# A change to a kernel

A Trainium2 kernel in raw Bass. Each change is traced through the code before it is run; then its result is given, and at the end why.

## The inputs

From the reference program:

~~~python
kernel_name = 'mk_lm_tower_d1_tok_ids1024_r4_347945'
~~~

The reference program's inputs, by name, type and shape:

~~~text
x: int32 [64, 256]
L0_tok_embed_table: float32 [32768, 256]
L0_attn_Wf: float32 [256, 256]
L0_attn_Wi: float32 [256, 256]
L0_attn_Wh: float32 [256, 256]
L0_ffn_fast_b: float32 [16, 16]
L0_ffn_w_fc: float32 [1024, 256]
L0_ffn_w_proj: float32 [256, 1024]
L0_ffn_u: float32 [1024, 16]
L0_ffn_v: float32 [16, 256]
L0_ffn_gate: float32 []
~~~

## The kernel

This version passes the check below. Parts that the changes do not touch are left out, as marked.

~~~python
from contextlib import ExitStack
import concourse.bass as bass
from concourse import mybir
ALU = mybir.AluOpType
ACT = mybir.ActivationFunctionType
AX = mybir.AxisListType.X
F32 = mybir.dt.float32
F16 = mybir.dt.float16
BF16 = mybir.dt.bfloat16
I32 = mybir.dt.int32
P = 128
SEQS, T = 64, 256
D = 256
V = 32768
HID = 1024
R = 16
CHUNK = 512
N = SEQS * T // CHUNK
TILES = CHUNK // P
KD = D // P
FC = HID // P
EPS = 1e-5
FMAX = 3.4028234663852886e38
EXPONENT = 0x7F800000
W_TOP = 2.0 ** 10
LOW_TOP = 2.0 ** 10
RELU_TOP = 2.0 ** 6
FIRST_LOOP, LAST_LOOP = 3, N - 4
def build(nc, ids, table, wf, wi, wh, fast_b, w_fc, w_proj, u, v, gate, out):
    ctx = ExitStack()
    with ctx:
        def sb(name, shape, dt=F32):
            return ctx.enter_context(nc.sbuf_tensor(name, shape, dt))
        def sem(name):
            return ctx.enter_context(nc.semaphore(name))
        ident = sb("ident", [P, P])
# ... lines 37 to 51 left out
        h0 = sb("h0", [P, 2, TILES, D])
# ... lines 53 to 76 left out
        w_raw = sb("w_raw", [P, 6, D])
        w_max = sb("w_max", [P, 6])
        w_pow = sb("w_pow", [P, 6], I32)
        w_inv = sb("w_inv", [P, 6])
        fc_raw = sb("fc_raw", [P, FC, D])
        fc_a = sb("fc_a", [P, FC, D])
        fc_b = sb("fc_b", [P, FC, D])
        fc_s = sb("fc_s", [P, 3, FC])
        fc_inv = sb("fc_inv", [P, FC])
        pj_raw = sb("pj_raw", [P, KD, HID])
        pj_a = sb("pj_a", [P, KD, HID])
        pj_s = sb("pj_s", [P, 3, KD])
        pj_b = sb("pj_b", [P, KD, P])
        u_raw = sb("u_raw", [P, FC, R])
        u_0 = sb("u_0", [P, FC, R])
        u_1 = sb("u_1", [P, FC, R])
        u_hi = sb("u_hi", [P, FC, R], F16)
        u_parts = sb("u_parts", [P, FC, 2, 2, 2, R])
        u_sum = sb("u_sum", [P, FC])
        u_max = sb("u_max", [P, FC])
        u_pow = sb("u_pow", [P, FC], I32)
        u_inv = sb("u_inv", [P, FC])
        bound = sb("bound", [P, FC])
        bound_1 = sb("bound_1", [P, 1])
        bound_b = sb("bound_b", [P, P])
        bound_2 = sb("bound_2", [P, 1])
# ... lines 103 to 119 left out
        turned = ctx.enter_context(nc.psum_tensor("turned", [P, 1024], F32))
        y_ps = ctx.enter_context(nc.psum_tensor("y_ps", [P, TILES, D], F32))
        bank = [ctx.enter_context(nc.psum_tensor(f"bank{k}", [P, CHUNK], F32)) for k in range(4)]
# ... lines 123 to 126 left out
        fc_area = [turned[:, 0:512], turned[:, 512:1024], y_half[0], turned[:, 0:512]]
# ... lines 128 to 130 left out
        dve_chain = sem("dve_chain")
        ids_turned, idx_ready, ids_masked = sem("ids_turned"), sem("idx_ready"), sem("ids_masked")
        w_scaled, w_turned, w_hi_ready, w_lo_ready = (sem(x) for x in ("w_scaled", "w_turned", "w_hi_ready", "w_lo_ready"))
        fb_turned, fb_ready, a_ready, a_copied, a_summed, a_rooted, a_scaled, a_turned, low_a_ready = (sem(x) for x in (
            "fb_turned", "fb_ready", "a_ready", "a_copied", "a_summed", "a_rooted", "a_scaled", "a_turned", "low_a_ready"))
        anorm_spread, bound_set, bound_spread, u_ready, u_turned, u_copied = (sem(x) for x in (
            "anorm_spread", "bound_set", "bound_spread", "u_ready", "u_turned", "u_copied"))
        abs_summed, fc_cut, pj_cut, scales_set = (sem(x) for x in ("abs_summed", "fc_cut", "pj_cut", "scales_set"))
        fc_ready, fc_turned, fc_copied, pj_ready, pj_turned, pj_copied, pj_spread = (sem(x) for x in (
            "fc_ready", "fc_turned", "fc_copied", "pj_ready", "pj_turned", "pj_copied", "pj_spread"))
        pool_passed, dve_passed = sem("pool_passed"), sem("dve_passed")
        raw_cleared = sem("raw_cleared")
        idx_set = sem("idx_set")
        gathered = [sem("gathered_even"), sem("gathered_odd")]
# ... lines 145 to 173 left out
        def wait(eng, s, count):
            if not isinstance(count, int) or count > 0:
                eng.wait_ge(s, count)
        def pass_on(eng, passed, n):
            if not isinstance(n, int):
                eng.sem_inc(passed, 1)
        def steps(eng, step):
            for n in range(FIRST_LOOP):
                step(n, n // 2, n % 2)
            with eng.Fori(0, (LAST_LOOP + 1 - FIRST_LOOP) // 2) as i:
                step(i * 2 + FIRST_LOOP, i + FIRST_LOOP // 2, FIRST_LOOP % 2)
                step(i * 2 + FIRST_LOOP + 1, i + (FIRST_LOOP + 1) // 2, (FIRST_LOOP + 1) % 2)
            for n in range(LAST_LOOP + 1, N + 1):
                step(n, n // 2, n % 2)
        def known_below(n, limit):
            return not isinstance(n, int) or n < limit
        block = ctx.enter_context(nc.Block())
        @block.sync
        def _(sp):
# ... lines 193 to 198 left out
            sp.dma_start(u_raw[:, :, :], u.rearrange("(g p) r -> p g r", p=P)).then_inc(low_in, 16)
            sp.dma_start(fc_raw[:, :, :], w_fc.rearrange("(g p) d -> p g d", p=P)).then_inc(fc_in, 16)
            sp.dma_start(pj_raw[:, :, :], w_proj.rearrange("(g p) f -> p g f", p=P)).then_inc(pj_in, 16)
            def step(n, h, par):
                if isinstance(n, int) and n == 0:
                    return
                m, even = n - 1, 1 - par
                first = sp.snap(m * CHUNK) if not isinstance(m, int) else m * CHUNK
                sp.wait_ge(out_ready, m + 1)
                sp.dma_start(out[bass.ds(first, CHUNK), :].rearrange("(j p) d -> p j d", p=P),
                             out_sb[:, even, :, :]).then_inc(stored[even], 16)
# ... lines 210 to 213 left out
        def _(pool):
            pool.memset(ident[:, :], 0.0).then_inc(blank_ready, 1)
            pool.memset(minus_half[:, :], -0.5).then_inc(consts_ready, 1)
            pool.memset(plus_half[:, :], 0.5).then_inc(consts_ready, 1)
            pool.memset(ones[:, :], 1.0).then_inc(consts_ready, 1)
            pool.wait_ge(blank_ready, 1)
            pool.affine_select(out=ident[:, :], in_=ident[:, :], compare_op=ALU.not_equal, fill=1.0, base=0,
                               pattern=[[-1, P]], channel_multiplier=1).then_inc(ident_ready, 1)
            def clear(c, par):
                wait(pool, raw_split, 2 * (c - 1))
                pass_on(pool, pool_passed, c)
                pool.memset(rows_raw[:, par, :, :], 0.0).then_inc(raw_cleared, 1)
            def gather(c, par):
                pool.tensor_copy(idx_now[:, par, :], idx_all[:, bass.ds(c * TILES, TILES)]).then_inc(idx_set, 1)
                pool.wait_ge(raw_cleared, c + 1)
                pool.wait_ge(idx_set, c + 1)
                pass_on(pool, pool_passed, c)
                for j in range(TILES):
                    pool.indirect_dma_start(
                        rows_raw[:, par, j, :], None, table,
                        bass.IndirectOffsetOnAxis(ap=idx_now[:, par, j:j + 1], axis=0),
                        bounds_check=V - 1, oob_is_err=False).then_inc(gathered[par], 16)
            def root(k, c):
                pool.wait_ge(moments_ready[k], TILES * (c + 1))
                pass_on(pool, pool_passed, c)
                pool.tensor_scalar(var_eps[k][:, :], moments[k][:, :, 1], EPS, None, ALU.add)\
                    .then_inc(var_ready[k], 1)
                pool.wait_ge(var_ready[k], c + 1)
                pool.tensor_tensor(rstd[k][:, :], var_eps[k][:, :], minus_half[:, :], ALU.pow)\
                    .then_inc(rstd_ready[k], 1)
# ... lines 244 to 246 left out
            pool.wait_ge(consts_ready, 3)
            gather(0, 0)
            gather(1, 1)
            root(0, 0)
            clear(2, 0)
            gather(2, 0)
            def subtract_fc():
                for g in range(FC):
                    pool.wait_ge(fc_cut, 2 * g + 2)
                    pool.tensor_tensor(fc_b[:, g, :], fc_b[:, g, :], fc_a[:, g, :], ALU.subtract)\
                        .then_inc(fc_ready, 1)
            def subtract_proj():
                for k in range(KD):
                    pool.wait_ge(pj_cut, 2 * k + 2)
                    pool.tensor_tensor(pj_raw[:, k, :], pj_raw[:, k, :], pj_a[:, k, :], ALU.subtract)\
                        .then_inc(pj_ready, 1)
            def step(n, h, par):
                m = n - 1
                if known_below(n, N - 1):
                    root(0, n + 1)
                if isinstance(n, int) and n == 0:
                    pool.wait_ge(a_summed, 1)
                    pool.tensor_tensor(a_norm[:, :], a_ss[:, :], plus_half[:, :], ALU.pow).then_inc(a_rooted, 1)
                if known_below(n, N):
                    for e in range(KD):
                        pool.wait_ge(cand_ready, 2 * n + e + 1)
                        wait(pool, scanned, 4 * (n - 1) + 2 * e + 2)
                        pool.wait_ge(gate_taken, 8 * n + 4 * e + 4)
                        pool.tensor_tensor(value[:, e, :], inp[:, e, :], cand[:, e, :], ALU.mult)\
                            .then_inc(value_ready, 1)
                        if isinstance(n, int) and n == 1:
                            (subtract_fc, subtract_proj)[e]()
                if isinstance(n, int) and n == 0:
                    root(1, n)
                if known_below(n, N - 3):
                    clear(n + 3, 1 - par)
                    gather(n + 3, 1 - par)
                if not isinstance(n, int) or 0 < n < N:
                    root(1, n)
                if not isinstance(n, int) or n > 0:
                    wait(pool, stored[1 - par], (h if par else h - 1) * 16)
                    pool.wait_ge(h1_ready, m + 1)
                    pool.wait_ge(y_scaled, m + 1)
                    pool.tensor_tensor(out_sb[:, 1 - par, :, :], y_sb[:, :, :], h1[:, 1 - par, :, :], ALU.add)\
                        .then_inc(out_ready, 1)
            steps(pool, step)
        @block.scalar
        def _(act):
# ... lines 295 to 299 left out
            for g in range(FC):
                act.activation(fc_a[:, g, :], fc_raw[:, g, :], ACT.Abs, accum_out=fc_s[:, 0, g:g + 1])\
                    .then_inc(abs_summed, 1)
            act.wait_ge(pj_in, 16)
            for k in range(KD):
                act.activation(pj_a[:, k, :], pj_raw[:, k, :], ACT.Abs, accum_out=pj_s[:, 0, k:k + 1])\
                    .then_inc(abs_summed, 1)
            def x_high(k, c):
                act.wait_ge(x_turned[k], c + 1)
                act.activation(x_hi[k][:, :, :], turned_cols, ACT.Copy).then_inc(x_hi_ready[k], 1)
            x_high(0, 0)
            def low_high(m):
                act.wait_ge(low_done, m + 1)
                wait(act, fc_done, FC * m)
                act.activation(low[:, :], bank[0][:, :], ACT.Copy).then_inc(low_hi_ready, 1)
            def copy_fc(b):
                k, g = divmod(4 * b, FC)
                act.wait_ge(fc_turned, b + 1)
                act.activation(fc_t[:, k, g * P:(g + 4) * P], fc_area[b], ACT.Copy).then_inc(fc_copied, 1)
            def copy_proj(b):
                act.wait_ge(pj_turned, b + 1)
                act.activation(proj_t[:, 2 * b:2 * b + 2, :], y_ps[:, 2 * (b % 2):2 * (b % 2) + 2, :], ACT.Copy)\
                    .then_inc(pj_copied, 1)
            def step(n, h, par):
                m = n - 1
                front = known_below(n, N)
                back = not isinstance(n, int) or n > 0
                def columns():
                    wait(act, fc_done, FC * m)
                    x_high(1, m)
# ... lines 330 to 386 left out
        def _(pe):
            pe.wait_ge(ident_ready, 1)
            pe.wait_ge(ids_masked, 1)
            pe.transpose(y_ps[:, 0, 0:P], ids_f[:, 3, :], ident[:, :]).then_inc(ids_turned, 1)
            pe.wait_ge(w_scaled, 1)
            for b in range(3):
                for q in range(4):
                    k, g = divmod(4 * b + q, 6)
                    ins = pe.transpose(bank[b][:, q * P:(q + 1) * P], w_raw[:, g, k * P:(k + 1) * P], ident[:, :])
                ins.then_inc(w_turned, 1)
            def low_rank_product(p):
                if p == 0:
                    pe.wait_ge(low_in, 64)
                    pe.transpose(y_ps[0:R, 2, 32:32 + R], fb_sb[:, :], ident[0:R, 0:R]).then_inc(fb_turned, 1)
                if p == 1:
                    pe.wait_ge(fb_ready, 1)
                    pe.matmul(y_ps[0:R, 1, :], fb_t[:, :], v_sb[:, :], start=True, stop=True).then_inc(a_ready, 1)
                if p == 5:
                    pe.wait_ge(a_scaled, 2)
                    for k in range(KD):
                        pe.transpose(y_ps[:, 2, 64 + k * R:64 + (k + 1) * R], a_sb[:, k * P:(k + 1) * P],
                                     ident[0:R, 0:R]).then_inc(a_turned, 1)
                    pe.matmul(y_ps[:, 2, 0:R], a_nb[:, :], ident[0:R, 0:R], start=True, stop=True)\
                        .then_inc(anorm_spread, 1)
            def turn(k, c):
                pe.wait_ge(normed_ready[k], TILES * (c + 1))
                for e in range(KD):
                    for j in range(TILES):
                        ins = pe.transpose(turned_cols[:, e, j * P:(j + 1) * P],
                                           normed[k][:, j, e * P:(e + 1) * P], ident[:, :])
                ins.then_inc(x_turned[k], 1)
            turn(0, 0)
            def turn_bound():
                pe.wait_ge(bound_set, 1)
                pe.transpose(y_ps[:, 2, P:D], bound_b[:, :], ident[:, :]).then_inc(bound_spread, 1)
            def spread_proj_scale():
                pe.wait_ge(scales_set, KD)
                for k in range(KD):
                    ins = pe.matmul(y_ps[:, 3, k * P:(k + 1) * P], pj_b[:, k, :], ident[:, :], start=True, stop=True)
                ins.then_inc(pj_spread, 1)
            def turn_fc(b):
                if b == 3:
                    pe.wait_ge(fc_copied, 1)
                for q in range(4):
                    k, g = divmod(4 * b + q, FC)
                    pe.wait_ge(fc_ready, g + 1)
                    ins = pe.transpose(fc_area[b][:, q * P:(q + 1) * P], fc_b[:, g, k * P:(k + 1) * P], ident[:, :])
                ins.then_inc(fc_turned, 1)
            def turn_u():
                pe.wait_ge(u_ready, 1)
                pe.wait_ge(fc_copied, 4)
                for b in range(2):
                    for q in range(4):
                        ins = pe.transpose(y_half[b][:, q * P:(q + 1) * P],
                                           u_parts[:, 4 * b + q, :, :, :, :].rearrange("p a b c r -> p (a b c r)"),
                                           ident[:, :])
                    ins.then_inc(u_turned, 1)
            def turn_proj(b):
                pe.wait_ge(pj_ready, KD)
                if b < 2:
                    pe.wait_ge(u_copied, 2)
                else:
                    pe.wait_ge(pj_copied, b - 1)
                for f in range(2):
                    for k in range(KD):
                        ins = pe.transpose(y_ps[:, 2 * (b % 2) + f, k * P:(k + 1) * P],
                                           pj_raw[:, k, (2 * b + f) * P:(2 * b + f + 1) * P], ident[:, :])
                ins.then_inc(pj_turned, 1)
            def low_rank(n, m, front):
                pe.wait_ge(x_hi_ready[1], m + 1)
                pe.wait_ge(x_lo_ready[1], m + 1)
                if isinstance(n, int) and n == 1:
                    pe.wait_ge(low_a_ready, 1)
                if front:
                    pe.wait_ge(gate_taken, 8 * n + 1)
                else:
                    pe.wait_ge(relu_ready, FC * (n - 2) + 6)
                for k in range(KD):
                    pe.matmul(bank[0][:, :], low_a[:, k, :], x_hi[1][:, k, :], start=(k == 0), stop=False)
                    ins = pe.matmul(bank[0][:, :], low_a[:, k, :], x_lo[1][:, k, :], start=False, stop=(k == KD - 1))
                ins.then_inc(low_done, 1)
            def step(n, h, par):
                m = n - 1
                front = known_below(n, N)
                back = not isinstance(n, int) or n > 0
                if front:
                    pe.wait_ge(x_hi_ready[0], n + 1)
                    pe.wait_ge(x_lo_ready[0], n + 1)
                    for p in range(6):
# ... lines 476 to 485 left out
                        for k in range(KD):
                            for w in (w_hi, w_lo):
                                for x in (x_hi, x_lo):
                                    ins = pe.matmul(bank[gate_bank[p]][:, :], w[:, k, q, :], x[0][:, k, :],
                                                    start=(k == 0 and w is w_hi and x is x_hi),
                                                    stop=(k == KD - 1 and w is w_lo and x is x_lo))
                        ins.then_inc(gate_done, 1)
                        if back and p == 1:
                            pe.wait_ge(h1_ready, n)
                            turn(1, m)
                        if back and p == 3:
                            low_rank(n, m, True)
                        if isinstance(n, int) and n == 0:
                            low_rank_product(p)
                elif back:
                    pe.wait_ge(h1_ready, n)
                    turn(1, m)
                    low_rank(n, m, False)
                if isinstance(n, int) and n == 0:
                    turn(0, 1)
                    turn_bound()
                    spread_proj_scale()
                if isinstance(n, int) and n == 1:
                    pe.wait_ge(x_hi_ready[1], 1)
                    pe.wait_ge(x_lo_ready[1], 1)
                    for b in range(4):
                        turn_fc(b)
                    turn_u()
                    pe.wait_ge(u_copied, 2)
                    pe.wait_ge(u_ready, 1)
                for f in range(FC):
                    if back:
                        if f == 1:
                            pe.wait_ge(low_ready, m + 1)
                            pe.wait_ge(low_hi_ready, m + 1)
                        elif f > 3:
                            pe.wait_ge(relu_ready, FC * m + f - 3)
                        elif front:
                            pe.wait_ge(gate_taken, 8 * n + (5, 0, 6, 8)[f])
                        else:
# ... lines 526 to 542 left out
                if front:
# ... lines 544 to 547 left out
                    for j in range(TILES):
                        for e in range(KD):
                            ins = pe.transpose(turned_rows[:, j, e * P:(e + 1) * P],
                                               hid[:, e, j * P:(j + 1) * P], ident[:, :])
                    ins.then_inc(hid_turned, 1)
                if back:
                    wait(pe, y_scaled, m)
                    if isinstance(n, int) and n == 1:
                        pe.wait_ge(pj_copied, 4)
                    for f in range(FC):
# ... lines 558 to 560 left out
                        for j in range(TILES):
                            for part in (sq_hi, sq_lo):
                                ins = pe.matmul(y_ps[:, j, :], part[:, f, j * P:(j + 1) * P], proj_t[:, f, :],
                                                start=(f == 0 and j % 2 == 0 and part is sq_hi),
                                                stop=(f == FC - 1 and part is sq_lo), skip_group_check=True)
                    ins.then_inc(y_done, 1)
            steps(pe, step)
        @block.vector
        def _(dve):
            chain = [0]
            def mark(ins):
                chain[0] += 1
                return ins.then_inc(dve_chain, 1)
            def settle():
                dve.wait_ge(dve_chain, chain[0])
# ... lines 576 to 587 left out
            settle()
            dve.tensor_scalar(ids_f[:, 3, :], ids_f[:, 1, :], float(V), None, ALU.add).then_inc(ids_masked, 1)
            dve.wait_ge(ids_turned, 1)
            dve.tensor_copy(idx_all[:, :], y_ps[:, 0, 0:P]).then_inc(idx_ready, 1)
# ... lines 592 to 605 left out
            dve.tensor_copy(w_max[:, 0:1], w_inv[:, 0:1]).then_inc(w_scaled, 1)
            def guard(c, wait_h, par):
                dve.wait_ge(gathered[par], wait_h)
                wait(dve, h0_ready, c)
                dve.tensor_scalar(rows_pos[:, :, :], rows_raw[:, par, :, :], 0.0, FMAX, ALU.max, ALU.min)\
                    .then_inc(raw_split, 1)
                dve.tensor_scalar(rows_neg[:, :, :], rows_raw[:, par, :, :], 0.0, -FMAX, ALU.min, ALU.max)\
                    .then_inc(raw_split, 1)
            def guard_sum(c, par):
                dve.wait_ge(raw_split, 2 * (c + 1))
                dve.tensor_tensor(h0[:, par, :, :], rows_pos[:, :, :], rows_neg[:, :, :], ALU.add).then_inc(h0_ready, 1)
            def measure(k, c, rows):
                for j in range(TILES):
                    dve.bn_stats(stats[k][:, j, :], rows[:, j, :]).then_inc(stats_ready[k], 1)
                dve.wait_ge(stats_ready[k], TILES * (c + 1))
                pass_on(dve, dve_passed, c)
                for j in range(TILES):
                    dve.bn_aggr(moments[k][:, j, :], stats[k][:, j, :]).then_inc(moments_ready[k], 1)
            def normalise(k, c, rows):
                dve.wait_ge(rstd_ready[k], c + 1)
                wait(dve, x_turned[k], c)
                for j in range(TILES):
                    dve.tensor_scalar(normed[k][:, j, :], rows[:, j, :], moments[k][:, j, 0:1],
                                      rstd[k][:, j:j + 1], ALU.subtract, ALU.mult).then_inc(normed_ready[k], 1)
            def x_low(k, c):
                dve.wait_ge(x_hi_ready[k], c + 1)
                dve.tensor_tensor(x_lo[k][:, :, :], turned_cols, x_hi[k][:, :, :], ALU.subtract)\
                    .then_inc(x_lo_ready[k], 1)
            def scale_low_rank():
                dve.wait_ge(a_rooted, 1)
                mark(dve.tensor_scalar(a_norm[:, :], a_norm[:, :], 2.0 ** -60, None, ALU.max))
                settle()
                mark(dve.tensor_scalar(a_pow[:, :], a_norm[:, :].bitcast(I32), EXPONENT, None, ALU.bitwise_and))
                settle()
                mark(dve.reciprocal(a_inv[:, :], a_pow[:, :].bitcast(F32)))
                settle()
                dve.wait_ge(consts_ready, 3)
                dve.wait_ge(a_copied, 1)
                dve.tensor_scalar(a_sb[:, :], a_sb[:, :], a_inv[:, :], LOW_TOP, ALU.mult, ALU.mult).then_inc(a_scaled, 1)
                dve.tensor_scalar(a_nb[:, :], ones[0:R, :], a_pow[:, :].bitcast(F32), None, ALU.mult).then_inc(a_scaled, 1)
            def split_low_rank():
                dve.wait_ge(a_turned, KD)
                a_cols = y_ps[:, 2, 64:64 + KD * R].rearrange("p (k r) -> p k r", k=KD)
                mark(dve.tensor_copy(a_hi[:, :, :], a_cols))
                settle()
                low_av = low_a[:, :, :].rearrange("p k (s a u r) -> p k s a u r", s=2, a=2, u=2)
                for s in range(2):
                    for q in range(2):
                        mark(dve.tensor_copy(low_av[:, :, s, 0, q, :], a_hi[:, :, :]))
                        mark(dve.tensor_tensor(low_av[:, :, s, 1, q, :], a_cols, a_hi[:, :, :], ALU.subtract))
                settle()
                dve.tensor_copy(a_nb[:, 0:1], a_inv[:, :]).then_inc(low_a_ready, 1)
            def over_rank(column):
                return column.unsqueeze(2).to_broadcast([P, FC, R])
            def prepare_scales():
                dve.wait_ge(abs_summed, FC + KD)
                mark(dve.tensor_scalar(fc_s[:, 0, :], fc_s[:, 0, :], 1 / D, 1e-5, ALU.mult, ALU.max))
                mark(dve.tensor_scalar(pj_s[:, 0, :], pj_s[:, 0, :], 1 / HID, 1e-5, ALU.mult, ALU.max))
                dve.wait_ge(anorm_spread, 1)
                dve.wait_ge(low_in, 64)
                mark(dve.scalar_tensor_tensor(u_0[:, :, :], u_raw[:, :, :], gate_sb[:, :],
                                              y_ps[:, 2, 0:R].unsqueeze(1).to_broadcast([P, FC, R]),
                                              ALU.mult, ALU.mult))
                settle()
                for q, half in ((1, 0.5), (2, -0.5)):
                    mark(dve.tensor_scalar(fc_s[:, q, :], fc_s[:, 0, :], half, None, ALU.mult))
                    mark(dve.tensor_scalar(pj_s[:, q, :], pj_s[:, 0, :], half, None, ALU.mult))
                mark(dve.reciprocal(fc_inv[:, :], fc_s[:, 0, :]))
                mark(dve.tensor_reduce(u_sum[:, :], u_0[:, :, :], AX, ALU.add, apply_absolute_value=True))
                settle()
                mark(dve.tensor_scalar(bound[:, :], u_sum[:, :], 32.0, None, ALU.mult))
                mark(dve.tensor_tensor(u_1[:, :, :], u_0[:, :, :], over_rank(fc_inv[:, :]), ALU.mult))
                settle()
                mark(dve.scalar_tensor_tensor(bound[:, :], fc_s[:, 0, :], 256.0, bound[:, :], ALU.mult, ALU.add))
                mark(dve.tensor_reduce(u_max[:, :], u_1[:, :, :], AX, ALU.max, apply_absolute_value=True))
                settle()
                mark(dve.tensor_reduce(bound_1[:, :], bound[:, :], AX, ALU.max))
                mark(dve.tensor_scalar(u_max[:, :], u_max[:, :], 1 / LOW_TOP, 2.0 ** -10, ALU.mult, ALU.max))
                settle()
                dve.tensor_scalar(bound_b[:, :], ones[:, :], bound_1[:, :], None, ALU.mult).then_inc(bound_set, 1)
                mark(dve.tensor_scalar(u_pow[:, :], u_max[:, :].bitcast(I32), EXPONENT, None, ALU.bitwise_and))
                settle()
                mark(dve.tensor_scalar(u_max[:, :], u_pow[:, :].bitcast(F32), 1 / LOW_TOP, None, ALU.mult))
                settle()
                mark(dve.reciprocal(u_inv[:, :], u_max[:, :]))
                settle()
                for k in range(KD):
                    dve.tensor_scalar(pj_b[:, k, :], ones[:, :], pj_s[:, 0, k:k + 1], None, ALU.mult)\
                        .then_inc(scales_set, 1)
            def cut_fc():
                for g in range(FC):
                    for side, q, beyond in ((fc_a, 2, ALU.is_lt), (fc_b, 1, ALU.is_gt)):
                        dve.tensor_scalar(side[:, g, :], fc_raw[:, g, :], fc_s[:, q, g:g + 1], u_inv[:, g:g + 1],
                                          beyond, ALU.mult).then_inc(fc_cut, 1)
            def split_u():
                mark(dve.scalar_tensor_tensor(u_1[:, :, :], u_1[:, :, :], 1 / LOW_TOP, over_rank(u_inv[:, :]),
                                              ALU.mult, ALU.mult))
                settle()
                mark(dve.tensor_copy(u_hi[:, :, :], u_1[:, :, :]))
                settle()
                for q in range(4):
                    mark(dve.tensor_copy(u_parts[:, :, q // 2, q % 2, 0, :], u_hi[:, :, :]))
                    mark(dve.tensor_tensor(u_parts[:, :, q // 2, q % 2, 1, :], u_1[:, :, :], u_hi[:, :, :], ALU.subtract))
                dve.wait_ge(bound_spread, 1)
                mark(dve.tensor_reduce(bound_2[:, :], y_ps[:, 2, P:D], AX, ALU.max))
                settle()
                mark(dve.tensor_scalar(bound_pow[:, :], bound_2[:, :].bitcast(I32), EXPONENT, None, ALU.bitwise_and))
                settle()
                mark(dve.tensor_scalar(grow[:, :], bound_pow[:, :].bitcast(F32), 1 / RELU_TOP, None, ALU.mult))
                settle()
                mark(dve.reciprocal(shrink[:, :], grow[:, :]))
                mark(dve.tensor_tensor(relu_scale[:, :], fc_s[:, 0, :], u_max[:, :], ALU.mult))
                settle()
                mark(dve.tensor_scalar(relu_scale[:, :], relu_scale[:, :], shrink[:, :], None, ALU.mult))
                mark(dve.tensor_tensor(grow[:, :], grow[:, :], grow[:, :], ALU.mult))
                settle()
                dve.wait_ge(pj_spread, 1)
                dve.tensor_scalar(proj_scale[:, :], y_ps[:, 3, :], grow[:, :], None, ALU.mult).then_inc(u_ready, 1)
            def cut_proj():
                for k in range(KD):
                    dve.tensor_scalar(pj_a[:, k, :], pj_raw[:, k, :], pj_s[:, 2, k:k + 1], None, ALU.is_lt)\
                        .then_inc(pj_cut, 1)
                    dve.tensor_scalar(pj_raw[:, k, :], pj_raw[:, k, :], pj_s[:, 1, k:k + 1], None, ALU.is_gt)\
                        .then_inc(pj_cut, 1)
            guard(0, 64, 0)
            guard_sum(0, 0)
            dve.wait_ge(h0_ready, 1)
            measure(0, 0, h0[:, 0, :, :])
            for b in range(3):
                dve.wait_ge(w_hi_ready, b + 1)
                whole = [w[:, :, :, :].rearrange("p k g e -> p (k g e)")[:, b * 512:(b + 1) * 512] for w in (w_hi, w_lo)]
                dve.tensor_tensor(whole[1], bank[b][:, :], whole[0], ALU.subtract).then_inc(w_lo_ready, 1)
            normalise(0, 0, h0[:, 0, :, :])
            guard(1, 64, 1)
            guard_sum(1, 1)
            x_low(0, 0)
            def step(n, h, par):
                m = n - 1
                front = known_below(n, N)
                back = not isinstance(n, int) or n > 0
                def x_low_1(m):
                    wait(dve, fc_done, FC * m)
                    x_low(1, m)
                if known_below(n, N - 1):
                    dve.wait_ge(h0_ready, n + 2)
                    measure(0, n + 1, h0[:, 1 - par, :, :])
                if isinstance(n, int) and n == 0:
                    normalise(0, 1, h0[:, 1, :, :])
                if back:
                    x_low_1(m)
                def candidate(e):
                    dve.wait_ge(gate_taken, 8 * n + 4 * e + 4)
                    wait(dve, value_ready, 2 * (n - 1) + e + 1)
                    dve.tensor_tensor(cand[:, e, :], cand_lin[:, e, :], cand_sig[:, e, :], ALU.max)\
                        .then_inc(cand_ready, 1)
                def scan(e):
                    dve.wait_ge(value_ready, 2 * n + e + 1)
                    wait(dve, hid_turned, n)
                    for s in range(CHUNK // T):
                        at = slice(s * T, (s + 1) * T)
                        dve.tensor_tensor_scan(hid[:, e, at], forget[:, e, at], value[:, e, at], 0.5,
                                               ALU.mult, ALU.add).then_inc(scanned, 1)
                if front:
                    candidate(0)
                if isinstance(n, int) and n == 0:
                    scale_low_rank()
                elif known_below(n, N - 1):
                    normalise(0, n + 1, h0[:, 1 - par, :, :])
                if front:
                    scan(0)
                if back:
                    dve.wait_ge(low_hi_ready, m + 1)
                    dve.tensor_tensor(low[64:P, :], bank[0][64:P, :], low[64:P, :], ALU.subtract)\
                        .then_inc(low_ready, 1)
                if isinstance(n, int) and n == 1:
                    cut_fc()
                    split_u()
                if known_below(n, N - 2):
                    guard(n + 2, 64 * (h + 2), par)
                if front:
                    candidate(1)
                if front:
                    scan(1)
                if isinstance(n, int) and n == 0:
                    x_low(0, 1)
                    split_low_rank()
                    prepare_scales()
                if isinstance(n, int) and n == 1:
                    cut_proj()
                for p in range(FC // 2):
                    if back:
                        dve.wait_ge(sq_ready, 4 * m + p + 1)
                        wait(dve, y_done, m)
                        dve.tensor_copy(sq_hi[:, 2 * p:2 * p + 2, :], sq[:, p % 2, :, :]).then_inc(sq_hi_ready, 1)
                        dve.wait_ge(sq_hi_ready, 4 * m + p + 1)
                        dve.tensor_tensor(sq_lo[:, 2 * p:2 * p + 2, :], sq[:, p % 2, :, :],
                                          sq_hi[:, 2 * p:2 * p + 2, :], ALU.subtract).then_inc(sq_lo_ready, 1)
                    if p == 1 and known_below(n, N - 1) and not (isinstance(n, int) and n == 0):
                        dve.wait_ge(gate_done, 6 * (n + 1))
                        x_low(0, n + 1)
                if front:
                    dve.wait_ge(hid_turned, n + 1)
                    wait(dve, out_ready, n - 1)
                    dve.tensor_tensor(h1[:, par, :, :], turned_rows, h0[:, par, :, :], ALU.add).then_inc(h1_ready, 1)
                    dve.wait_ge(h1_ready, n + 1)
                    measure(1, n, h1[:, par, :, :])
                if known_below(n, N - 2):
                    guard_sum(n + 2, par)
                if front:
                    normalise(1, n, h1[:, par, :, :])
                if back:
                    dve.wait_ge(y_done, m + 1)
                    wait(dve, out_ready, m)
                    dve.wait_ge(u_ready, 1)
                    dve.tensor_tensor(y_sb[:, :, :], y_ps[:, :, :],
                                      proj_scale[:, :].unsqueeze(1).to_broadcast([P, TILES, D]), ALU.mult)\
                        .then_inc(y_scaled, 1)
            steps(dve, step)
def kernel(x, L0_tok_embed_table, L0_attn_Wf, L0_attn_Wi, L0_attn_Wh, L0_ffn_fast_b, L0_ffn_w_fc, L0_ffn_w_proj,
           L0_ffn_u, L0_ffn_v, L0_ffn_gate):
# ... lines 826 to 835 left out
    aps = [nc.dram_tensor(name, a.shape, mybir.dt.from_np(a.dtype), kind="ExternalInput").ap()
           for name, a in arrays.items()]
    out = nc.dram_tensor("out", (SEQS * T, D), F32, kind="ExternalOutput").ap()
# ... lines 839 to 842 left out
~~~

## The check

Each version is built for the chip and then run in the instruction-level simulator with its race detector on. The run must end, and the outputs must be finite and agree with the reference within bounds. A version can fail by a data race, a semaphore race, a deadlock, NaN or inf, wrong values, a read of memory that it has not written, or a refusal by the build. The simulator fills memory that was never written with NaN and refuses most reads of bytes that still belong to an earlier tile.

## Change 1, to the kernel above

~~~diff
--- before.py
+++ after.py
@@ -80,7 +80,8 @@
         w_inv = sb("w_inv", [P, 6])
         fc_raw = sb("fc_raw", [P, FC, D])
         fc_a = sb("fc_a", [P, FC, D])
-        fc_b = sb("fc_b", [P, FC, D])
+        fc_b = sb("fc_b", [P, FC, D], BF16)
+        u_diag = sb("u_diag", [P, FC, P], BF16)
         fc_s = sb("fc_s", [P, 3, FC])
         fc_inv = sb("fc_inv", [P, FC])
         pj_raw = sb("pj_raw", [P, KD, HID])
@@ -135,7 +136,8 @@
             "fb_turned", "fb_ready", "a_ready", "a_copied", "a_summed", "a_rooted", "a_scaled", "a_turned", "low_a_ready"))
         anorm_spread, bound_set, bound_spread, u_ready, u_turned, u_copied = (sem(x) for x in (
             "anorm_spread", "bound_set", "bound_spread", "u_ready", "u_turned", "u_copied"))
-        abs_summed, fc_cut, pj_cut, scales_set = (sem(x) for x in ("abs_summed", "fc_cut", "pj_cut", "scales_set"))
+        abs_summed, u_scaled, diag_ready, scales_set = (sem(x) for x in (
+            "abs_summed", "u_scaled", "diag_ready", "scales_set"))
         fc_ready, fc_turned, fc_copied, pj_ready, pj_turned, pj_copied, pj_spread = (sem(x) for x in (
             "fc_ready", "fc_turned", "fc_copied", "pj_ready", "pj_turned", "pj_copied", "pj_spread"))
         pool_passed, dve_passed = sem("pool_passed"), sem("dve_passed")
@@ -250,19 +252,10 @@
             root(0, 0)
             clear(2, 0)
             gather(2, 0)
-            def subtract_fc():
-                for g in range(FC):
-                    pool.wait_ge(fc_cut, 2 * g + 2)
-                    pool.tensor_tensor(fc_b[:, g, :], fc_b[:, g, :], fc_a[:, g, :], ALU.subtract)\
-                        .then_inc(fc_ready, 1)
-            def subtract_proj():
-                for k in range(KD):
-                    pool.wait_ge(pj_cut, 2 * k + 2)
-                    pool.tensor_tensor(pj_raw[:, k, :], pj_raw[:, k, :], pj_a[:, k, :], ALU.subtract)\
-                        .then_inc(pj_ready, 1)
             def step(n, h, par):
                 m = n - 1
-                if known_below(n, N - 1):
+                first = isinstance(n, int) and n == 1
+                if known_below(n, N - 1) and not first:
                     root(0, n + 1)
                 if isinstance(n, int) and n == 0:
                     pool.wait_ge(a_summed, 1)
@@ -274,10 +267,14 @@
                         pool.wait_ge(gate_taken, 8 * n + 4 * e + 4)
                         pool.tensor_tensor(value[:, e, :], inp[:, e, :], cand[:, e, :], ALU.mult)\
                             .then_inc(value_ready, 1)
-                        if isinstance(n, int) and n == 1:
-                            (subtract_fc, subtract_proj)[e]()
                 if isinstance(n, int) and n == 0:
                     root(1, n)
+                    pool.wait_ge(u_scaled, 1)
+                    pool.tensor_tensor(u_diag[:, :, :], ident[:, :].unsqueeze(1).to_broadcast([P, FC, P]),
+                                       u_inv[:, :].unsqueeze(2).to_broadcast([P, FC, P]), ALU.mult)\
+                        .then_inc(diag_ready, 1)
+                if first:
+                    root(0, n + 1)
                 if known_below(n, N - 3):
                     clear(n + 3, 1 - par)
                     gather(n + 3, 1 - par)
@@ -429,13 +426,14 @@
                     pe.wait_ge(fc_copied, 1)
                 for q in range(4):
                     k, g = divmod(4 * b + q, FC)
-                    pe.wait_ge(fc_ready, g + 1)
-                    ins = pe.transpose(fc_area[b][:, q * P:(q + 1) * P], fc_b[:, g, k * P:(k + 1) * P], ident[:, :])
+                    ins = pe.matmul(fc_area[b][:, q * P:(q + 1) * P], fc_b[:, g, k * P:(k + 1) * P], u_diag[:, g, :],
+                                    start=True, stop=True)
                 ins.then_inc(fc_turned, 1)
             def turn_u():
-                pe.wait_ge(u_ready, 1)
-                pe.wait_ge(fc_copied, 4)
                 for b in range(2):
+                    pe.wait_ge(u_ready, b + 1)
+                    if b == 0:
+                        pe.wait_ge(fc_copied, 4)
                     for q in range(4):
                         ins = pe.transpose(y_half[b][:, q * P:(q + 1) * P],
                                            u_parts[:, 4 * b + q, :, :, :, :].rearrange("p a b c r -> p (a b c r)"),
@@ -503,16 +501,19 @@
                     low_rank(n, m, False)
                 if isinstance(n, int) and n == 0:
                     turn(0, 1)
-                    turn_bound()
-                    spread_proj_scale()
                 if isinstance(n, int) and n == 1:
                     pe.wait_ge(x_hi_ready[1], 1)
                     pe.wait_ge(x_lo_ready[1], 1)
+                    pe.wait_ge(fc_ready, FC)
+                    pe.wait_ge(diag_ready, 1)
                     for b in range(4):
                         turn_fc(b)
+                        if b == 1:
+                            turn_bound()
+                            spread_proj_scale()
                     turn_u()
                     pe.wait_ge(u_copied, 2)
-                    pe.wait_ge(u_ready, 1)
+                    pe.wait_ge(u_ready, 2)
                 for f in range(FC):
                     if back:
                         if f == 1:
@@ -661,43 +662,47 @@
                 dve.wait_ge(abs_summed, FC + KD)
                 mark(dve.tensor_scalar(fc_s[:, 0, :], fc_s[:, 0, :], 1 / D, 1e-5, ALU.mult, ALU.max))
                 mark(dve.tensor_scalar(pj_s[:, 0, :], pj_s[:, 0, :], 1 / HID, 1e-5, ALU.mult, ALU.max))
+                settle()
+                for q, half in ((1, 0.5), (2, -0.5)):
+                    mark(dve.tensor_scalar(fc_s[:, q, :], fc_s[:, 0, :], half, None, ALU.mult))
+                    mark(dve.tensor_scalar(pj_s[:, q, :], pj_s[:, 0, :], half, None, ALU.mult))
+                mark(dve.reciprocal(fc_inv[:, :], fc_s[:, 0, :]))
+                settle()
+            def make_ternary(weights, below, scales, ternary, parts, ready):
+                for g in range(parts):
+                    mark(dve.tensor_scalar(below[:, g, :], weights[:, g, :], scales[:, 2, g:g + 1], None, ALU.is_lt))
+                settle()
+                for g in range(parts):
+                    dve.scalar_tensor_tensor(ternary[:, g, :], weights[:, g, :], scales[:, 1, g:g + 1],
+                                             below[:, g, :], ALU.is_gt, ALU.subtract).then_inc(ready, 1)
+            def scale_u():
                 dve.wait_ge(anorm_spread, 1)
                 dve.wait_ge(low_in, 64)
                 mark(dve.scalar_tensor_tensor(u_0[:, :, :], u_raw[:, :, :], gate_sb[:, :],
                                               y_ps[:, 2, 0:R].unsqueeze(1).to_broadcast([P, FC, R]),
                                               ALU.mult, ALU.mult))
                 settle()
-                for q, half in ((1, 0.5), (2, -0.5)):
-                    mark(dve.tensor_scalar(fc_s[:, q, :], fc_s[:, 0, :], half, None, ALU.mult))
-                    mark(dve.tensor_scalar(pj_s[:, q, :], pj_s[:, 0, :], half, None, ALU.mult))
-                mark(dve.reciprocal(fc_inv[:, :], fc_s[:, 0, :]))
                 mark(dve.tensor_reduce(u_sum[:, :], u_0[:, :, :], AX, ALU.add, apply_absolute_value=True))
+                mark(dve.tensor_tensor(u_1[:, :, :], u_0[:, :, :], over_rank(fc_inv[:, :]), ALU.mult))
                 settle()
                 mark(dve.tensor_scalar(bound[:, :], u_sum[:, :], 32.0, None, ALU.mult))
-                mark(dve.tensor_tensor(u_1[:, :, :], u_0[:, :, :], over_rank(fc_inv[:, :]), ALU.mult))
+                mark(dve.tensor_reduce(u_max[:, :], u_1[:, :, :], AX, ALU.max, apply_absolute_value=True))
                 settle()
                 mark(dve.scalar_tensor_tensor(bound[:, :], fc_s[:, 0, :], 256.0, bound[:, :], ALU.mult, ALU.add))
-                mark(dve.tensor_reduce(u_max[:, :], u_1[:, :, :], AX, ALU.max, apply_absolute_value=True))
-                settle()
+                mark(dve.tensor_scalar(u_max[:, :], u_max[:, :], 1 / LOW_TOP, 2.0 ** -10, ALU.mult, ALU.max))
+                settle()
+                mark(dve.tensor_scalar(u_pow[:, :], u_max[:, :].bitcast(I32), EXPONENT, None, ALU.bitwise_and))
                 mark(dve.tensor_reduce(bound_1[:, :], bound[:, :], AX, ALU.max))
-                mark(dve.tensor_scalar(u_max[:, :], u_max[:, :], 1 / LOW_TOP, 2.0 ** -10, ALU.mult, ALU.max))
-                settle()
+                settle()
+                mark(dve.tensor_scalar(u_max[:, :], u_pow[:, :].bitcast(F32), 1 / LOW_TOP, None, ALU.mult))
                 dve.tensor_scalar(bound_b[:, :], ones[:, :], bound_1[:, :], None, ALU.mult).then_inc(bound_set, 1)
-                mark(dve.tensor_scalar(u_pow[:, :], u_max[:, :].bitcast(I32), EXPONENT, None, ALU.bitwise_and))
-                settle()
-                mark(dve.tensor_scalar(u_max[:, :], u_pow[:, :].bitcast(F32), 1 / LOW_TOP, None, ALU.mult))
-                settle()
-                mark(dve.reciprocal(u_inv[:, :], u_max[:, :]))
-                settle()
+                settle()
+                dve.reciprocal(u_inv[:, :], u_max[:, :]).then_inc(u_scaled, 1)
                 for k in range(KD):
                     dve.tensor_scalar(pj_b[:, k, :], ones[:, :], pj_s[:, 0, k:k + 1], None, ALU.mult)\
                         .then_inc(scales_set, 1)
-            def cut_fc():
-                for g in range(FC):
-                    for side, q, beyond in ((fc_a, 2, ALU.is_lt), (fc_b, 1, ALU.is_gt)):
-                        dve.tensor_scalar(side[:, g, :], fc_raw[:, g, :], fc_s[:, q, g:g + 1], u_inv[:, g:g + 1],
-                                          beyond, ALU.mult).then_inc(fc_cut, 1)
             def split_u():
+                dve.wait_ge(u_scaled, 1)
                 mark(dve.scalar_tensor_tensor(u_1[:, :, :], u_1[:, :, :], 1 / LOW_TOP, over_rank(u_inv[:, :]),
                                               ALU.mult, ALU.mult))
                 settle()
@@ -706,6 +711,10 @@
                 for q in range(4):
                     mark(dve.tensor_copy(u_parts[:, :, q // 2, q % 2, 0, :], u_hi[:, :, :]))
                     mark(dve.tensor_tensor(u_parts[:, :, q // 2, q % 2, 1, :], u_1[:, :, :], u_hi[:, :, :], ALU.subtract))
+                settle()
+                dve.tensor_copy(bound_2[:, :], bound_1[:, :]).then_inc(u_ready, 1)
+            def set_output_scales():
+                dve.wait_ge(u_ready, 1)
                 dve.wait_ge(bound_spread, 1)
                 mark(dve.tensor_reduce(bound_2[:, :], y_ps[:, 2, P:D], AX, ALU.max))
                 settle()
@@ -721,12 +730,6 @@
                 settle()
                 dve.wait_ge(pj_spread, 1)
                 dve.tensor_scalar(proj_scale[:, :], y_ps[:, 3, :], grow[:, :], None, ALU.mult).then_inc(u_ready, 1)
-            def cut_proj():
-                for k in range(KD):
-                    dve.tensor_scalar(pj_a[:, k, :], pj_raw[:, k, :], pj_s[:, 2, k:k + 1], None, ALU.is_lt)\
-                        .then_inc(pj_cut, 1)
-                    dve.tensor_scalar(pj_raw[:, k, :], pj_raw[:, k, :], pj_s[:, 1, k:k + 1], None, ALU.is_gt)\
-                        .then_inc(pj_cut, 1)
             guard(0, 64, 0)
             guard_sum(0, 0)
             dve.wait_ge(h0_ready, 1)
@@ -746,11 +749,16 @@
                 def x_low_1(m):
                     wait(dve, fc_done, FC * m)
                     x_low(1, m)
-                if known_below(n, N - 1):
+                first = isinstance(n, int) and n == 1
+                def measure_next():
                     dve.wait_ge(h0_ready, n + 2)
                     measure(0, n + 1, h0[:, 1 - par, :, :])
+                if known_below(n, N - 1) and not first:
+                    measure_next()
                 if isinstance(n, int) and n == 0:
                     normalise(0, 1, h0[:, 1, :, :])
+                    prepare_scales()
+                    make_ternary(fc_raw, fc_a, fc_s, fc_b, FC, fc_ready)
                 if back:
                     x_low_1(m)
                 def candidate(e):
@@ -769,7 +777,7 @@
                     candidate(0)
                 if isinstance(n, int) and n == 0:
                     scale_low_rank()
-                elif known_below(n, N - 1):
+                elif known_below(n, N - 1) and not first:
                     normalise(0, n + 1, h0[:, 1 - par, :, :])
                 if front:
                     scan(0)
@@ -777,8 +785,7 @@
                     dve.wait_ge(low_hi_ready, m + 1)
                     dve.tensor_tensor(low[64:P, :], bank[0][64:P, :], low[64:P, :], ALU.subtract)\
                         .then_inc(low_ready, 1)
-                if isinstance(n, int) and n == 1:
-                    cut_fc()
+                if first:
                     split_u()
                 if known_below(n, N - 2):
                     guard(n + 2, 64 * (h + 2), par)
@@ -789,9 +796,11 @@
                 if isinstance(n, int) and n == 0:
                     x_low(0, 1)
                     split_low_rank()
-                    prepare_scales()
-                if isinstance(n, int) and n == 1:
-                    cut_proj()
+                if first:
+                    set_output_scales()
+                    make_ternary(pj_raw, pj_a, pj_s, pj_raw, KD, pj_ready)
+                    measure_next()
+                    normalise(0, n + 1, h0[:, 1 - par, :, :])
                 for p in range(FC // 2):
                     if back:
                         dve.wait_ge(sq_ready, 4 * m + p + 1)
@@ -813,10 +822,12 @@
                     guard_sum(n + 2, par)
                 if front:
                     normalise(1, n, h1[:, par, :, :])
+                if isinstance(n, int) and n == 0:
+                    scale_u()
                 if back:
                     dve.wait_ge(y_done, m + 1)
                     wait(dve, out_ready, m)
-                    dve.wait_ge(u_ready, 1)
+                    dve.wait_ge(u_ready, 2)
                     dve.tensor_tensor(y_sb[:, :, :], y_ps[:, :, :],
                                       proj_scale[:, :].unsqueeze(1).to_broadcast([P, TILES, D]), ALU.mult)\
                         .then_inc(y_scaled, 1)
~~~

### Trace

1. The diff, in order.
 - `fc_b` becomes BF16; `u_diag` [P, FC, P] BF16 is new.
 - Semaphores `fc_cut` and `pj_cut` go; `u_scaled` and `diag_ready` come.
 - Pool: both subtract helpers go; `u_diag` is built at n=0; `root(0, 2)` moves behind the n=1 values.
 - PE: `turn_fc` becomes a matmul against `u_diag`; `turn_u` waits `u_ready` b+1; `turn_bound` and `spread_proj_scale` move from n=0 to n=1, after `turn_fc(1)`; the last wait becomes `u_ready` 2.
 - DVE: `prepare_scales` is split into `prepare_scales` and `scale_u`; `make_ternary` replaces `cut_fc` and `cut_proj`; `split_u` is split into `split_u` and `set_output_scales`; the measure and normalise of chunk 2 move later in n=1; the y scaling waits `u_ready` 2.

2. Space. `fc_b` drops from 8*256*4 = 8192 to 4096 bytes per partition, and `u_diag` adds 8*128*2 = 2048. The total falls.

3. Does `turn_fc` still compute the same thing? The stationary operand is `fc_b[:, g, k*P:(k+1)*P]` (rows p, columns d) and the moving one is `u_diag[p, j] = ident[p, j] * u_inv[p]`. The output at [d, j] is fc_b[j, d] * u_inv[j], which equals the old transpose of scaled weights. `u_inv` is the reciprocal of a masked exponent times 2^-10, a power of two, exact in BF16. The ternary values 1, 0 and -1 are exact too. Both operands are BF16 and the output is fp32 in PSUM. Each quarter has `start=True, stop=True`. The Trainium skill's PSUM page says that such a start clears bits, not data, so earlier quarters keep their values.

4. Ternary values. `below` = (w < -s/2), then (w > s/2) - below. The sign agrees with the old `fc_b - fc_a`. `fc_a` was written by ACT; `dve.wait_ge(abs_summed, FC + KD)` precedes, and ACT's abs work precedes its `x_high(0, 0)`. `settle()` stands between the two passes. `pj_raw` is rewritten in place by one instruction per k, after the pass that reads it has settled. `fc_ready` reaches 8 and `pj_ready` 2, matching `FC` and `KD`.

5. Who writes `u_diag`'s inputs? `u_inv` comes with `u_scaled` = 1, and Pool waits for it. `ident` is Pool's own earlier write; PE waits `ident_ready` before the gates, and Pool has waited `gate_taken` in step 0 before this instruction, so it is ordered. PE waits `diag_ready` 1 and `fc_ready` 8 before `turn_fc(0)`.

6. Is there a cycle in step 0? Pool runs `root(1, 0)` before waiting `u_scaled`. DVE does `normalise(1, 0)`, which needs that root, then `scale_u`. `scale_u` needs `anorm_spread`, issued by PE at p=5 after `a_scaled` 2, and DVE gives that in `scale_low_rank` earlier. It closes. Pool then gathers chunk 3, and DVE's `guard(3)` in step 1 waits 128 on the odd semaphore, two gathers of 64.

7. Step 1. DVE: `split_u` (`u_ready` 1), `guard(3)`, `candidate(1)` at `gate_taken` 16, `scan(1)` at `value_ready` 4, then `set_output_scales`. PE reaches `turn_bound` once six gates, `fc_ready` and `diag_ready` are in; neither needs that DVE tail. Pool gives value e=1 and only then waits in `root(0, 2)`, which DVE's `measure_next` feeds. `normalise(0, 2)` then receives its rstd. No cycle shows on printed lines. ACT's order of gate takes and u copies is in omitted lines 330 to 386, so that part cannot be traced.

8. Is `relu_scale` exposed now that `u_ready` 1 comes before its write? PE waits `u_ready` 2 before the first fc matmuls, so a relu that consumes an fc product follows the write. `turn_u` with b=1 writes `y_half[1]`; taking that as `y_ps` rows 2 and 3, it would overwrite the bound and the projection scale. It waits `u_ready` 2, which the last reader of both increments. No bytes are lost there.

9. Now the moved pair on PE. `y_ps` is [P, 4, 256] fp32, so rows 0 and 1 fill one 2 KiB bank and rows 2 and 3 the next. `turn_bound` writes `y_ps[:, 2, P:D]` and increments `bound_spread`. Immediately behind it, `pe.matmul(y_ps[:, 3, k * P:(k + 1) * P], ...)` writes the same bank on all four quadrants, twice. Its only wait is `scales_set` 2, which DVE gave at the end of step 0.
 DVE waits `u_ready` 1 (its own) and `bound_spread` 1, then runs `tensor_reduce(bound_2, y_ps[:, 2, P:D])`. `pj_spread` is waited only several instructions later. What orders the reduce with the spread matmuls?

10. Candidates for an order. `gate_taken` 16, `value_ready` 4 and `gathered` all derive from PE work before `turn_fc(0)`. `bound_spread` is set before the spread. PE has no wait on DVE between `turn_bound` and the spread other than the old `scales_set`. Neither direction is covered. The bytes are disjoint, but the Trainium skill's PSUM page says that TensorE writing and VectorE reading one bank and quadrant collide even at disjoint columns.

11. Did the older code have this too? There both PE calls ended step 0, before the gates of step 1. DVE's read lay in `split_u`, after `candidate(0)` had waited `gate_taken` 12, which implies later PE products. PE completes matmuls in order, so the spread was over before the read. Moving the pair behind the gates removed exactly that order. The similar spot `a_turned` followed by the `anorm_spread` matmul is protected, because `x_low(0, 1)` waits for `turn(0, 1)`, later on PE.

12. How likely is overlap in time? PE probably finishes the spread while DVE is still in `scan(1)`, so a purely temporal check might see nothing. A check on ordering sees an uncovered pair on every schedule.

13. Remaining places. `turn_fc(2)` uses `y_half[0]`, the other bank. DVE's read of `y_ps[:, 3, :]` waits `pj_spread`, and PE then touches that bank only after `u_ready` 2. `scale_u`'s read of `y_ps[:, 2, 0:R]` is settled before `bound_set`, which `turn_bound` waits for.

14. Weighing: arithmetic, counts and space hold, and the printed waits show no cycle. The one fault found is the unordered PE write and DVE read in the second `y_ps` bank during step 1. The forecast is a PSUM bank conflict reported as a race, with some doubt because the accesses share no bytes and are likely apart in time.

Verdict before the run: it fails with a data race (chance of passing: 40 in 100).

### Result

The version failed with a data race.

~~~text
PsumBankConflict: PSUM bank conflict (core 0): DVE READ(y_ps) and the earlier PE WRITE(y_ps) both use PSUM bank 3, partitions 0-31, and nothing orders them: the earlier instruction is PE instruction #161 and engine DVE is only synchronized with PE instructions through #159.
Prior Instruction I-1402 :  PE Matmult out=[dt.float32@y_ps_set+896:[[1024, 128], [1, 128]]] in=[dt.float32@ident_set:[[128, 128], [1, 128]], dt.float32@pj_b_set+128:[[256, 128], [1, 128]]] start_tensor_calc=True stop_tensor_calc=True tile_size=(128, 128) tile_position=(0, 0)  update:S[pj_spread]++1
Current Instruction I-3370 : DVE TensorReduce wait:S[bound_spread]>=1 out=[dt.float32@bound_2_set:[[1, 128], [1, 1]]] in=[dt.float32@y_ps_set+640:[[1024, 128], [1, 128]]] op=AluOpType.max axis=AxisListType.X  update:S[dve_chain]++1
~~~

## Trying a fix

Step 9 found it: PE #161, the second `spread_proj_scale` matmul, writes bank 3 while DVE's `bound_2` reduce waits `bound_spread`, which covers PE only through #159. `pj_spread` must be waited before that read. Of the printed `y_ps` reads, only this one needs it.

~~~diff
--- before.py
+++ after.py
@@ -717,4 +717,5 @@
                 dve.wait_ge(u_ready, 1)
                 dve.wait_ge(bound_spread, 1)
+                dve.wait_ge(pj_spread, 1)
                 mark(dve.tensor_reduce(bound_2[:, :], y_ps[:, 2, P:D], AX, ALU.max))
                 settle()
@@ -729,5 +730,4 @@
                 mark(dve.tensor_tensor(grow[:, :], grow[:, :], grow[:, :], ALU.mult))
                 settle()
-                dve.wait_ge(pj_spread, 1)
                 dve.tensor_scalar(proj_scale[:, :], y_ps[:, 3, :], grow[:, :], None, ALU.mult).then_inc(u_ready, 1)
             guard(0, 64, 0)
~~~

`pj_spread` is raised by the last spread matmul, so both DVE reads of bank 3 then follow every PE write there, and PE's next write waits `u_ready` 2. The spread needs only `scales_set` 2 from step 0, so the earlier wait closes no printed cycle. No count or space changes. The remaining risk is a second fault in the left-out ACT lines, such as the order of the fc and u copies, hidden by this stop. Chance of passing: 88 in 100.

The patched version passed the check.

The run confirms that waiting for `pj_spread` before the reduce clears the conflict and that no further fault shows in the simulator; the patched version was not run on a chip. The patch cures the fault.

The cause's "only this one needs it" is false: the `y_ps[:, 3, :]` read needs `pj_spread` too, and the moved wait still covers it. The forecast's "PE's next write waits `u_ready` 2" takes `y_half[1]` to lie in bank 3, a guess at a left-out line.

## Why change 1 failed

The deciding rule is on the Trainium skill's PSUM page: a TensorE write and a VectorE read of one bank and quadrant need an order even at disjoint columns. Before the change, later PE work covered the spread before the reduce: DVE waited `hid_turned` 1 in step 0 and `gate_taken` 12 in step 1.

On a chip an overlap raises `PSUM_COLLISION`, by the skill page, and can give the reader wrong data; nothing in the failing version prevents it, though whether the two meet in time is not run.

The trace in hindsight. Steps 9 and 10 decided it, and they hold.

Step 11 is false in "both PE calls ended step 0": the `hid` transposes with `hid_turned` follow them there, and DVE's wait for `hid_turned` 1 already covered the spread.

Step 7 is false in "PE reaches `turn_bound` once six gates, `fc_ready` and `diag_ready` are in": it also needs `h1_ready` 1, `x_hi_ready[1]`, `x_lo_ready[1]`, the waits of `low_rank` and others. None needs the DVE tail, so the conclusion stands.

The result settles step 12's doubt: the check goes by ordering. Step 7's ACT order and the placement of `y_half` in steps 8 and 13 rested on left-out lines; the patched version leaves both unchanged and passes.

To carry over. When PE work moves to a later step, list every PSUM bank and quadrant it writes and check that each DVE or ACT access there is ordered, before or after, against every PE write there, not only against the write of the bytes it touches. A direct wait or one that later PE work implies will do.
